# Image patch transformer with relative-position attention and gated multi-head attention

A Trainium2 kernel in raw Bass, and a series of changes to it. Each change is traced through the code, then its result is given.

The kernel runs 64 images through patch embedding, an 8-head attention block with relative-position scores, and a 12-head attention block whose heads are gated, with a residual projection at the end. Each turn but the shorter last one has 20 steps, one per head, and works on several images at once: it embeds one image while it runs the first block of another and the second block of the one before. The tensor engine fills two rotating PSUM banks in the fixed BANK_ORDER, 18 uses per bank and turn, and separate banks hold scores, transposed probabilities and contexts. The scalar and vector engines empty the banks, the pool engine scales probabilities and computes the inverse square roots, and the sync engine issues the DMAs. Semaphores alone order the engines: `s_q_full` and `s_q_free` count the bank uses, and further counters such as `s_score`, `s_exp`, `s_prob` and `s_pv` follow each head.

## The inputs

The reference program's inputs, by name, type and shape:

~~~text
x: float32 [64, 3, 224, 224]
L0_tok_W: float32 [192, 768]
L0_tok_b: float32 [192]
L0_tok_class_token: float32 [1, 192]
L0_tok_pos_embed: float32 [197, 192]
L0_attn_w_q: float32 [8, 192, 96]
L0_attn_w_k: float32 [8, 192, 96]
L0_attn_w_v: float32 [8, 192, 96]
L0_attn_w_o: float32 [8, 96, 192]
L0_attn_rel_emb: float32 [8, 199, 96, 1]
L0_ffn_qkv_w: float32 [192, 2304]
L0_ffn_qkv_b: float32 [2304]
L0_ffn_q_norm_w: float32 [64]
L0_ffn_q_norm_b: float32 [64]
L0_ffn_k_norm_w: float32 [64]
L0_ffn_k_norm_b: float32 [64]
L0_ffn_wg_w: float32 [192, 10]
L0_ffn_wg0_w: float32 [192, 2]
L0_ffn_wg1_w: float32 [192, 2]
L0_ffn_proj_w: float32 [768, 192]
L0_ffn_proj_b: float32 [192]
~~~

## The kernel

This version passes the check below. Parts that the changes do not touch are left out, as marked.

~~~python
from contextlib import ExitStack
import concourse.bass as bass
from concourse import mybir
ALU = mybir.AluOpType
ACT = mybir.ActivationFunctionType
AX = mybir.AxisListType
F32 = mybir.dt.float32
F32R = mybir.dt.float32r
IMAGES, CHANNELS, SIDE = 64, 3, 224
GRID = 14
PATCH = SIDE // GRID
DIM = 192
PATCHES = GRID * GRID
SEQ = PATCHES + 1
AH, AD = 8, 96
FH, FD = 12, 64
SHARED = 2
ROUTED = FH - SHARED
TOPK = 2
MAX_DIST = 100
LN_EPS = 1e-5
FLT_EPS = 1.1920929e-07
TILES = 2
HALF = PATCHES // TILES
ROWS = HALF + 1
COLS = TILES * ROWS
KEYS = (ROWS, HALF)
TILE_AT = (slice(0, ROWS), slice(ROWS, COLS))
PW = PATCH // 2
TOK_K = CHANNELS * PATCH
QK_W = 2 * FH * FD
V_W = FH * FD
GATES_W = 2 + SHARED + ROUTED
W1_W = 3 * AH * AD
W2_W = QK_W + V_W + GATES_W
CHUNK = 512
VCHUNK = 384
HEADS = AH + FH
AG, FG = AH // 2, FH // 2
LAG = 3
FILL = {
    0: [("qk2", 0, 1), ("qk2", 0, 2)], 1: [("qk2", 1, 0)], 2: [("qk2", 1, 1)], 3: [("qk2", 1, 2)],
    4: [("v2", 0, 1)], 5: [("v2", 1, 1)], 6: [("tok", 0)], 7: [("tok", 1)], 8: [("proj", 0)],
    9: [("v2", 0, 0)], 10: [("v2", 1, 0)], 11: [("x1t",)], 12: [("proj", 1)], 13: [("out", 0)], 14: [("out", 1)],
    15: [("v1", 0, 0)], 16: [("v1", 0, 1)], 17: [("x2t",), ("v1", 1, 0)], 18: [("v1", 1, 1)], 19: [("qk2", 0, 0)],
}
EARLY = [("qk2", 0, 0)]
PREP = {s: ("qk1", s + 1) for s in range(AH - 1)}
PREP |= {AH - 1 + 2 * j: ("ft", j) for j in range(FG)}
PREP[HEADS - 1] = ("qk1", 0)
BANK_ORDER = [u for s in range(HEADS) for u in FILL.get(s, []) + ([PREP[s]] if s in PREP else [])]
assert len(BANK_ORDER) % 2 == 0
BANK_USES = len(BANK_ORDER) // 2
BANK_USE = {name: n for n, name in enumerate(BANK_ORDER)}
V2_ORDER = [name[1:] for name in BANK_ORDER if name[0] == "v2"]
DVE_STEPS = 50
class Turn:
    def __init__(self, k, parity, half, att, ffn, tok, proj, before):
        self.k, self.p, self.half = k, parity, half
        self.att, self.ffn, self.tok, self.proj = att, ffn, tok, proj
        self.before = before
    def has(self, name):
        if name[0] in ("tok", "x1t", "v1") or name == ("qk1", 0):
            return self.tok
        if name[0] in ("qk1", "out", "x2t") or name in EARLY:
            return self.att
        return self.proj if name[0] == "proj" else self.ffn
    def head(self, g):
        if g < 0:
            return self.before.head(g + HEADS) if self.before else None
        return self.att if g < AH else self.ffn
def turns_before():
    t = Turn(-1, 1, 0, False, False, True, False, None)
    yield t
    t = Turn(0, 0, 0, True, False, True, False, t)
    yield t
    yield Turn(1, 1, 0, True, True, True, False, t)
def loop_turn(it, p):
    full = Turn(None, None, None, True, True, True, True, None)
    return Turn(it * 2 + (2 + p), p, it + 1, True, True, True, True, full)
LOOPS = (IMAGES - 4) // 2
def turns_after():
    t = Turn(None, None, None, True, True, True, True, None)
    for k in range(2 + 2 * LOOPS, IMAGES + 2):
        t = Turn(k, k % 2, k // 2, k < IMAGES, k <= IMAGES, k < IMAGES - 1, True, t)
        yield t
LAST_STEP = 12
def steps_of(t):
    last = isinstance(t.k, int) and t.k == IMAGES + 1
    return range(LAST_STEP + 1 if last else HEADS)
class Steps:
    def __init__(self, sem, base=0):
        self.sem, self.base, self.n = sem, base, 0
    def mark(self, ins):
        ins.then_inc(self.sem, 1)
        self.n += 1
    def value(self):
        return self.base + self.n
def vit_kernel(nc, x, tok_w, tok_b, cls, pos, w_q, w_k, w_v, w_o, rel_emb, qkv_w, qkv_b,
               qn_w, qn_b, kn_w, kn_b, wg, wg0, wg1, proj_w, proj_b, out):
    ext_w = 2 * (SEQ - 1) + 1
    dist_dram = nc.dram_tensor("dist_ext", (AH, SEQ, ext_w), F32, kind="Internal").ap()
    with ExitStack() as ctx:
        def sb(name, shape, dt=F32):
            return ctx.enter_context(nc.sbuf_tensor(name, shape, dt))
        def ps(name, shape):
            return ctx.enter_context(nc.psum_tensor(name, shape, F32))
        def sem(name):
            return ctx.enter_context(nc.semaphore(name))
# ... lines 110 to 207 left out
        s_pte = [sem("s_pte_act"), sem("s_pte_dve")]
        s_pv = sem("s_pv")
        s_ctx = sem("s_ctx")
        s_h1 = sem("s_h1")
        s_h1b = sem("s_h1b")
        s_qk2 = sem("s_qk2")
        s_sq = sem("s_sq")
        s_ss = sem("s_ss")
        s_qrstd = sem("s_qrstd")
        s_qn = sem("s_qn")
        s_v2 = sem("s_v2")
        s_glog = sem("s_glog")
        s_gexp = sem("s_gexp")
        s_ft = sem("s_ft")
        s_osb = sem("s_osb")
        s_out = [sem(f"s_out{p}") for p in range(2)]
        def ev(img, per_image, n):
            return img * per_image + n + 1
        def head_ev(t, g):
            return (t.k + 1) * HEADS + (g + 2)
        def pair_ev(t, u):
            return (t.k + 1) * (HEADS // 2) + (u + 2)
        def pass_over(eng, sem_, value):
            eng.wait_ge(sem_, value - 1)
            eng.sem_inc(sem_, 1)
        def q_bank(name):
            return bank_q[BANK_USE[name] % 2]
        def q_full(eng, t, name):
            n = BANK_USE[name]
            eng.wait_ge(s_q_full[n % 2], (t.k + 1) * BANK_USES + (n // 2 + 1))
        def q_wait_free(eng, t, name):
            n = BANK_USE[name]
            value = (t.k + 1) * BANK_USES + n // 2
            if not isinstance(value, int) or value > 0:
                eng.wait_ge(s_q_free[n % 2], value)
        def q_filled(ins, name):
            ins.then_inc(s_q_full[BANK_USE[name] % 2], 1)
        def q_free(eng, name, done, value):
            eng.wait_ge(done, value)
            eng.sem_inc(s_q_free[BANK_USE[name] % 2], 1)
        block = ctx.enter_context(nc.Block())
        x_rows = x.rearrange("n c (i r) w -> n c r i w", r=PATCH)
        N_MISC = 4 + 2 + 2 + 1 + 8 + 2 + AH + FG
        N_ZEROED = 3 + 7 + 4
        @block.sync
        def _(sp):
            def load_w1(dst_rows, src_rows):
                n = src_rows.stop - src_rows.start
                for k, w in enumerate((w_q, w_k, w_v)):
                    for dst, at in dst_rows:
                        o = dst[at:at + n, k * AH * AD:(k + 1) * AH * AD].rearrange("e (h d) -> e h d", h=AH)
                        sp.dma_start(o, w[:, src_rows, :].rearrange("h e d -> e h d")).then_inc(s_stage1, 16)
# ... lines 260 to 265 left out
            for t in range(TILES):
                sp.dma_start(posb[0:HALF, t, :], pos[1 + t * HALF:1 + (t + 1) * HALF, :]).then_inc(s_misc, 16)
                sp.dma_start(h0[0][0:HALF, t, :], row(tok_b).to_broadcast([HALF, DIM])).then_inc(s_misc, 16)
            sp.dma_start(posb[HALF:ROWS, 0, :], pos[0:1, :]).then_inc(s_misc, 16)
            sp.dma_start(h0[0][HALF:ROWS, 0, :], cls).then_inc(s_misc, 16)
            sp.dma_start(bqk[:, :], row(qkv_b[0:QK_W]).to_broadcast([ROWS, QK_W])).then_inc(s_misc, 16)
            sp.dma_start(bv[:, :], row(qkv_b[QK_W:QK_W + V_W]).to_broadcast([ROWS, V_W])).then_inc(s_misc, 16)
# ... lines 273 to 302 left out
            def load_x(img):
                for g in range(2):
                    for c in range(CHANNELS):
                        part = slice(g * TOK_K + c * PATCH, g * TOK_K + (c + 1) * PATCH)
                        w = SIDE - g * PW
                        src = x_rows[img, c, :, :, g * PW:SIDE] if isinstance(img, int) else \
                            x_rows[bass.ds(img, 1), c, :, :, g * PW:SIDE].rearrange("n r i w -> (n r) i w")
                        sp.dma_start(ximg[part, :, 0:w], src).then_inc(s_x, 16)
# ... lines 311 to 314 left out
            def turn(t):
                if t.proj:
                    img = t.k - 2
                    sp.wait_ge(s_osb, ev(img, TILES, 1) + 1)
                    at = (lambda a, b: out[img, a:b, :]) if isinstance(img, int) else \
                        (lambda a, b: out[bass.ds(img, 1), a:b, :].rearrange("n s e -> (n s) e"))
                    o = osb[t.p]
                    sp.dma_start(at(1, ROWS), o[0:HALF, 0, :]).then_inc(s_out[t.p], 16)
                    sp.dma_start(at(0, 1), o[HALF:ROWS, 0, :]).then_inc(s_out[t.p], 16)
                    sp.dma_start(at(ROWS, SEQ), o[0:HALF, 1, :]).then_inc(s_out[t.p], 16)
                if t.tok and not (isinstance(t.k, int) and t.k + 2 >= IMAGES):
                    q_full(sp, t, ("tok", 1))
                    load_x(t.k + 2)
# ... lines 328 to 337 left out
        def _(pe):
# ... lines 339 to 351 left out
            nc.tensor.transpose(bank_s[1][0:AH, 0:r1], rel_sum[0:r1, 1, :], ident[0:r1, 0:r1]).then_inc(s_rel_t, 1)
            def embed(bank, r):
                for w in range(PW):
                    cols = ximg[:, r * 7:(r + 1) * 7, :].rearrange("k i (j w) -> k i j w", w=PATCH)[:, :, :, w]
                    ins = nc.tensor.matmul(bank[0:HALF, 0:DIM], cols, wtok[:, w, :],
                                           start=(w == 0), stop=(w == PW - 1))
                return ins
            def transpose_x(bank, n):
                for t in range(TILES):
                    nc.tensor.transpose(bank[:, t * ROWS:(t + 1) * ROWS], xn[n][:, t, 0:128], ident[0:ROWS, 0:ROWS])
                    ins = nc.tensor.transpose(bank[:, COLS + t * ROWS:COLS + (t + 1) * ROWS],
                                              xn[n][:, t, 128:256], ident[0:ROWS, 0:ROWS])
                return ins
            def terms(n, w):
                hi_a, lo_a, hi_c, lo_c = w
                return [(xh[n][:, 0, :], lo_a), (xl[n][:, :], hi_a), (xh[n][:, 1, :], lo_c),
                        (xh[n][:, 1, :], hi_c), (xh[n][:, 0, :], hi_a)]
            def rows_by(bank_out, n, w, t, cols):
                tt = terms(n, w)
                for i, (a, b) in enumerate(tt):
                    ins = nc.tensor.matmul(bank_out, a[:, TILE_AT[t]], b[:, cols], start=(i == 0), stop=(i == len(tt) - 1))
                return ins
            pe.wait_ge(s_wtok_c, 16)
            def fill(t, name):
# ... lines 376 to 410 left out
                elif name[0] == "ft":
                    j = name[1]
                    for k in range(2):
                        for r in range(TILES):
                            if j == 0 and k == 0:
                                pe.wait_ge(s_qn, ev(t.k - 1, TILES, r))
                            a = k * V_W + j * 128
                            ins = nc.tensor.transpose(bank[:, k * COLS + r * ROWS:k * COLS + (r + 1) * ROWS],
# ... lines 419 to 434 left out
            def fill_or_pass(t, name):
                if t.has(name):
                    fill(t, name)
                else:
                    q_wait_free(pe, t, name)
                    pe.sem_inc(s_q_full[BANK_USE[name] % 2], 1)
                    pe.sem_inc(s_q_free[BANK_USE[name] % 2], 1)
            def score(t, g):
                if not t.head(g):
                    return pass_over(pe, s_score, head_ev(t, g))
                if AH > g - 2 >= 0 and t.att:
                    pe.wait_ge(s_logit, ev(t.k, AH, g - 2))
                else:
                    pe.wait_ge(s_exp, head_ev(t, g - 2))
                if g < AH:
                    pe.wait_ge(s_qkt, ev(t.k, AH, g))
                    q, k = qkt[g % 2][:, 0, :], qkt[g % 2][:, 1, :]
                else:
                    j = (g - AH) // 2
                    pe.wait_ge(s_ft, ev(t.k - 1, FG, j))
                    q, k = qz[j % 2][g % 2], kt[j % 2][:, :]
                for r in range(TILES):
                    ins = nc.tensor.matmul(bank_s[g % 2][0:ROWS, r * COLS:(r + 1) * COLS], q[:, TILE_AT[r]], k,
                                           start=True, stop=True)
                ins.then_inc(s_score, 1)
            def transpose_p(t, g):
                if t.head(g) is None:
                    return None
                if not t.head(g):
                    return pass_over(pe, s_pt, head_ev(t, g))
                pe.wait_ge(s_prob, head_ev(t, g))
                pe.wait_ge(s_pte[g % 2], pair_ev(t, g // 2 - 1))
                for kt_ in range(TILES):
# ... lines 468 to 472 left out
            def mix(t, g):
# ... lines 474 to 483 left out
                if gg < AH:
                    o, v = bank[0:AD, (g % 2) * COLS:(g % 2 + 1) * COLS], v1
                    cols = slice(gg * AD, (gg + 1) * AD)
                    if gg == 0:
                        pe.wait_ge(s_v1, ev(t.k, 4, 3))
                else:
                    f = gg - AH
                    o, v = bank[(f % 2) * 64:(f % 2) * 64 + 64, 0:COLS], v2
                    cols = slice(f * FD, (f + 1) * FD)
                    if f == 0:
                        pe.wait_ge(s_v2, ev(t.k - 1, 4, 3))
                for kt_ in range(TILES):
                    n = KEYS[kt_]
                    ins = nc.tensor.matmul(o, v[0:n, kt_, cols], probt[g % 2][0:n, kt_, :],
                                           start=(kt_ == 0), stop=(kt_ == 1))
                ins.then_inc(s_pv, 1)
            def turn(t):
                for s in steps_of(t):
                    for name in FILL.get(s, []):
                        fill_or_pass(t, name)
                    transpose_p(t, s - LAG)
                    mix(t, s - LAG - 1)
                    if s in PREP:
                        fill_or_pass(t, PREP[s])
                    score(t, s)
# ... lines 509 to 520 left out
        def _(act):
            def split_weights(tiles, first, n):
                for i, st in enumerate((stage_a, stage_c)):
                    act.wait_ge(s_staged, first + i + 1)
                    nc.scalar.activation(tiles[2 * i][:, :], st[:, 0:n], ACT.Copy).then_inc(s_whi, 1)
            act.wait_ge(s_wload, 32)
            for half in range(2):
                src = wtok_rows[:, half, :].rearrange("e (cr g w) -> e w g cr", g=2, w=PW)
# ... lines 529 to 532 left out
            for n in range(16):
                act.wait_ge(s_wtok_t, n + 1)
                half, w = n // PW, n % PW
                nc.scalar.activation(wtok[:, w, half * 96:(half + 1) * 96], bank_t[n % 2][0:96, 0:96],
                                     ACT.Copy).then_inc(s_wtok_c, 1)
            split_weights(w1, 0, W1_W)
            split_weights(w2, 2, W2_W)
            def split_hi(t, name, n):
                q_full(act, t, name)
                nc.scalar.activation(xh[n][:, :, :].rearrange("p a n -> p (a n)"), q_bank(name)[:, 0:2 * COLS],
                                     ACT.Copy).then_inc(s_xhi[n], 1)
            def v_copy(t, name):
                _, r, c = name
                q_full(act, t, name)
                if (r, c) == (0, 0):
                    act.wait_ge(s_pv, head_ev(t, AH - 1))
                nc.scalar.activation(v1[:, r, c * VCHUNK:(c + 1) * VCHUNK], q_bank(name)[0:ROWS, 0:VCHUNK],
                                     ACT.Copy).then_inc(s_v1, 1)
                q_free(act, name, s_v1, ev(t.k + 1, 4, r * 2 + c))
            def qk_copy(t, h):
                name = ("qk1", h)
                img = t.k + 1 if h == 0 else t.k
                q_full(act, t, name)
                act.wait_ge(s_score, head_ev(t, h - 2 if h >= 2 else AH - 1 if h == 0 else -1))
                nc.scalar.activation(qkt[h % 2][:, :, :].rearrange("p a n -> p (a n)"),
                                     q_bank(name)[0:AD, 0:2 * COLS], ACT.Copy).then_inc(s_qkt, 1)
                q_free(act, name, s_qkt, ev(img, AH, h))
            def turned(t, j):
                name = ("ft", j)
                q_full(act, t, name)
                act.wait_ge(s_score, head_ev(t, AH + 2 * (j - 2) + 1 if j >= 2 else -1))
                bank = q_bank(name)
                for a in range(2):
                    r = slice(64 * a, 64 * a + 64)
                    nc.scalar.activation(qz[j % 2][a][r, :], bank[r, 0:COLS], ACT.Identity,
                                         bias=aff[r, 1:2], scale=aff[r, 0:1])
                nc.scalar.activation(kt[j % 2][:, :], bank[:, COLS:2 * COLS], ACT.Identity,
                                     bias=aff[:, 3:4], scale=aff[:, 2:3]).then_inc(s_ft, 1)
                q_free(act, name, s_ft, ev(t.k - 1, FG, j))
            def exps(t, g):
                if not t.head(g):
                    return pass_over(act, s_exp, head_ev(t, g))
                act.wait_ge(s_max, head_ev(t, g))
                act.wait_ge(s_pt, head_ev(t, g - 4))
                for r in range(TILES):
                    a = logits[g % 2][:, r, 0:SEQ] if g < AH else bank_s[g % 2][0:ROWS, r * COLS:r * COLS + SEQ]
                    ins = nc.scalar.activation(prob[g % 4][:, r, 0:SEQ], a, ACT.Exp,
                                               bias=negmax[g % 4][:, r:r + 1],
                                               accum_out=psumr[g % 4][:, r:r + 1])
                ins.then_inc(s_exp, 1)
            def pt_copy(t, g):
                if g % 2 or t.head(g) is None:
                    return None
                if not t.head(g):
                    return pass_over(act, s_pte[0], pair_ev(t, g // 2))
                act.wait_ge(s_pt, head_ev(t, g))
                act.wait_ge(s_pv, head_ev(t, g - 2))
                nc.scalar.activation(probt[0][:, :, :].rearrange("p a n -> p (a n)"),
                                     bank_t[0][0:ROWS, 0:2 * COLS], ACT.Copy).then_inc(s_pte[0], 1)
            def ctx_copy(t, u):
                if t.head(2 * u) is None:
                    return None
                if not t.head(2 * u):
                    return pass_over(act, s_ctx, pair_ev(t, u))
                act.wait_ge(s_pv, head_ev(t, 2 * u + 1))
                uu = u % (HEADS // 2)
                if uu < AG:
                    nc.scalar.activation(ctx1[:, 2 * uu:2 * uu + 2, :].rearrange("p a n -> p (a n)"),
                                         bank_c[u % 2][0:AD, 0:2 * COLS], ACT.Copy).then_inc(s_ctx, 1)
                else:
                    nc.scalar.activation(ctx2[:, uu - AG, :], bank_c[u % 2][:, 0:COLS],
                                         ACT.Copy).then_inc(s_ctx, 1)
            def squares(t, r):
                act.wait_ge(s_qk2, ev(t.k - 1, 6, r * 3 + 2))
                if r == 1:
                    act.wait_ge(s_ss, ev(t.k - 1, TILES, 0))
                nc.scalar.activation(sq[:, :], qk2[:, r, :], ACT.Square).then_inc(s_sq, 1)
            def turn(t):
                for s in steps_of(t):
                    if s % 2 == 0:
                        ctx_copy(t, (s - LAG - 3) // 2)
                    for name in FILL.get(s, []):
                        if name[0] == "x1t" and t.tok:
                            split_hi(t, name, 0)
                        if name[0] == "x2t" and t.att:
                            split_hi(t, name, 1)
                        if name[0] == "v1" and t.tok:
                            v_copy(t, name)
                    pt_copy(t, s - LAG)
                    if s in PREP and t.has(PREP[s]):
                        kind, n = PREP[s]
                        (qk_copy if kind == "qk1" else turned)(t, n)
                    exps(t, s)
                    if t.ffn and s in (1, 3):
                        squares(t, s // 2)
                    if t.ffn and s == 6:
                        act.wait_ge(s_glog, t.k)
                        nc.scalar.activation(gexp[:, :, 0:GATES_W], glog[:, :, 0:GATES_W],
                                             ACT.Exp).then_inc(s_gexp, 1)
            for s in (s_exp, s_pte[0], s_ctx):
                act.sem_inc(s, 1)
            for t in turns_before():
                turn(t)
            with act.Fori(0, LOOPS) as it:
                for p in range(2):
                    turn(loop_turn(it, p))
# ... lines 639 to 641 left out
        def _(dve):
            chain = Steps(s_dve)
            def step(ins):
                chain.mark(ins)
                return ins
            def ready(apart=False):
                dve.wait_ge(s_dve, chain.value())
                if apart:
                    dve.sem_inc(s_apart, 1)
# ... lines 651 to 672 left out
            for st in (stage_a, stage_c):
                nc.vector.tensor_scalar(st[:, 0:AH * AD], st[:, 0:AH * AD], float(AD) ** -0.5, None,
                                        ALU.mult).then_inc(s_staged, 1)
            def split_weights(tiles, first, n):
                for i, st in enumerate((stage_a, stage_c)):
                    dve.wait_ge(s_whi, first + i + 1)
                    for half in range(2):
                        cols = slice(half * (n // 2), (half + 1) * (n // 2))
                        nc.vector.tensor_tensor(tiles[2 * i + 1][:, cols], st[:, cols],
                                                tiles[2 * i][:, cols].bitcast(F32), ALU.subtract).then_inc(s_wlo, 1)
# ... lines 683 to 703 left out
            def statistics(h, n):
                for r in range(TILES):
                    step(nc.vector.bn_stats(bn[n][:, r, :], h[:, r, :]))
                ready(apart=True)
                for r in range(TILES):
                    step(nc.vector.bn_aggr(mv[n][:, r, :], bn[n][:, r, :]))
                ready()
                nc.vector.tensor_scalar(var[n][:, :], mv[n][:, :, 1], LN_EPS, None, ALU.add).then_inc(s_var[n], 1)
            def normalise(h, n, img):
                dve.wait_ge(s_rstd[n], img + 1)
                for r in range(TILES):
                    step(nc.vector.tensor_scalar(xn[n][:, r, 0:DIM], h[:, r, :], mv[n][:, r, 0:1],
                                                 rstd[n][:, r:r + 1], ALU.subtract, ALU.mult))
                ready()
                nc.vector.tensor_copy(xn[n][:, :, DIM:], xn[n][:, :, 128:DIM]).then_inc(s_xn[n], 1)
            def split_lo(t, name, n, img):
                dve.wait_ge(s_xhi[n], img + 1)
                bank = q_bank(name)
                step(nc.vector.tensor_tensor(xl[n][:, :], bank[:, 0:COLS], xh[n][:, 0, :].bitcast(F32), ALU.subtract))
                nc.vector.tensor_tensor(xh[n][64:128, 1, :], bank[64:128, COLS:2 * COLS],
                                        xh[n][64:128, 1, :].bitcast(F32), ALU.subtract).then_inc(s_xlo[n], 1)
                q_free(dve, name, s_xlo[n], img + 1)
            def by_tile(bank, rows, n):
                return bank[0:rows, 0:TILES * n].rearrange("p (t e) -> p t e", t=TILES)
            two = lambda a: a[:, :, 0:4].rearrange("p t (s n) -> p t s n", s=2)
            b2 = lambda a: a[:, :, 0:2].unsqueeze(3).to_broadcast([ROWS, TILES, 2, 2])
            b10 = lambda a: a.to_broadcast([ROWS, TILES, ROUTED])
            def add_bias(t, name):
                kind, r, c = name
                q_full(dve, t, name)
                if kind == "qk2":
                    img = t.k if name in EARLY else t.k - 1
                    cols, done, n = slice(c * CHUNK, (c + 1) * CHUNK), s_qk2, ev(img, 6, r * 3 + c)
                    nc.vector.tensor_tensor(qk2[:, r, cols], q_bank(name)[0:ROWS, :], bqk[:, cols],
                                            ALU.add).then_inc(s_qk2, 1)
                else:
                    cols, done, n = slice(c * VCHUNK, (c + 1) * VCHUNK), s_v2, ev(t.k - 1, 4, V2_ORDER.index((r, c)))
                    if (r, c) == V2_ORDER[0]:
                        dve.wait_ge(s_pv, head_ev(t, -1))
                    nc.vector.tensor_tensor(v2[:, r, cols], q_bank(name)[0:ROWS, 0:VCHUNK], bv[:, cols],
                                            ALU.add).then_inc(s_v2, 1)
                    if c == 1:
                        step(nc.vector.tensor_copy(glog[:, r, 0:GATES_W], q_bank(name)[0:ROWS, VCHUNK:VCHUNK + GATES_W]))
                        ready()
                q_free(dve, name, done, n)
            def variance(t, r):
                dve.wait_ge(s_sq, ev(t.k - 1, TILES, r))
                nc.vector.reduce_sum(ss[:, r, :], sq[:, :].rearrange("p (h d) -> p h d", d=FD),
                                     AX.X).then_inc(s_ss, 1)
                dve.wait_ge(s_ss, ev(t.k - 1, TILES, r))
                nc.vector.tensor_scalar(ss[:, r, :], ss[:, r, :], 1.0 / FD, LN_EPS, ALU.mult,
                                        ALU.add).then_inc(s_qvar, 1)
            def normalise_qk(t, r):
                dve.wait_ge(s_qrstd, ev(t.k - 1, TILES, r))
                view = qk2[:, r, :].rearrange("p (h d) -> p h d", d=FD)
                nc.vector.tensor_tensor(view, view, ss[:, r, :].unsqueeze(2).to_broadcast([ROWS, 2 * FH, FD]),
                                        ALU.mult).then_inc(s_qn, 1)
            def gate_logits(t):
                lg = glog
                step(nc.vector.tensor_reduce(gmax[:, :, 0:2], two(lg), AX.X, ALU.max))
                step(nc.vector.tensor_reduce(gmax[:, :, 2:3], lg[:, :, 4:14], AX.X, ALU.max))
                ready()
                step(nc.vector.tensor_tensor(two(lg), two(lg), b2(gmax), ALU.subtract))
                ready()
                nc.vector.tensor_tensor(lg[:, :, 4:14], lg[:, :, 4:14], b10(gmax[:, :, 2:3]),
                                        ALU.subtract).then_inc(s_glog, 1)
            def gates(t):
                dve.wait_ge(s_gexp, t.k)
                ge = gexp
                step(nc.vector.tensor_reduce(gsum[:, :, 0:2], two(ge), AX.X, ALU.add))
                step(nc.vector.tensor_reduce(gsum[:, :, 2:3], ge[:, :, 4:14], AX.X, ALU.add))
                ready()
                step(nc.vector.reciprocal(gsum[:, :, :], gsum[:, :, :]))
                ready()
                step(nc.vector.tensor_tensor(two(glog), two(ge), b2(gsum), ALU.mult))
                step(nc.vector.tensor_tensor(ge[:, :, 4:14], ge[:, :, 4:14], b10(gsum[:, :, 2:3]), ALU.mult))
                ready(apart=True)
                for r in range(TILES):
                    step(nc.vector.max(gtop[:, r, :], ge[:, r, 4:14]))
                ready()
                step(nc.vector.memset(gtop[:, :, TOPK:], -1.0))
                ready(apart=True)
                for r in range(TILES):
                    step(nc.vector.match_replace(gcut[:, r, :], gtop[:, r, :], ge[:, r, 4:20], -2.0))
                ready()
                step(nc.vector.scalar_tensor_tensor(out=gsel[:, :, :], in0=gcut[:, :, 0:ROUTED], scalar=-1.5,
                                                    in1=ge[:, :, 4:14], op0=ALU.is_lt, op1=ALU.mult))
                ready()
                step(nc.vector.tensor_reduce(gden[:, :], gsel[:, :, :], AX.X, ALU.add))
                ready()
                step(nc.vector.tensor_scalar(gden[:, :], gden[:, :], FLT_EPS, None, ALU.max))
                ready()
                step(nc.vector.reciprocal(gden[:, :], gden[:, :]))
                ready()
                step(nc.vector.scalar_tensor_tensor(out=gden[:, :], in0=gden[:, :], scalar=2.0 * TOPK,
                                                    in1=glog[:, :, 1], op0=ALU.mult, op1=ALU.mult))
                step(nc.vector.scalar_tensor_tensor(out=gate[:, :, 0:SHARED], in0=glog[:, :, 2:4],
                                                    scalar=2.0 * SHARED,
                                                    in1=glog[:, :, 0:1].to_broadcast([ROWS, TILES, SHARED]),
                                                    op0=ALU.mult, op1=ALU.mult))
                ready()
                step(nc.vector.tensor_tensor(gate[:, :, SHARED:], gsel[:, :, :],
                                             gden[:, :].unsqueeze(2).to_broadcast([ROWS, TILES, ROUTED]),
                                             ALU.mult))
                ready()
            def maxes(t, g):
                if not t.head(g):
                    return pass_over(dve, s_max, head_ev(t, g))
                dve.wait_ge(s_score, head_ev(t, g))
                bank = bank_s[g % 2]
                nm = negmax[g % 4]
                if g < AH:
                    dve.wait_ge(s_exp, head_ev(t, g - 2))
                    dve.sem_inc(s_apart, 1)
                    for r in range(TILES):
                        ins = nc.vector.tensor_tensor_reduce(
                            logits[g % 2][:, r, 0:SEQ], bank[0:ROWS, r * COLS:r * COLS + SEQ],
                            dist[:, r, g, 0:SEQ], 1.0, -3.0e38, ALU.add, ALU.max, nm[:, 2 + r:3 + r])
                    ins.then_inc(s_logit, 1)
                    dve.wait_ge(s_logit, ev(t.k, AH, g))
                    nc.vector.tensor_scalar(nm[:, 0:TILES], nm[:, 2:4], -1.0, None, ALU.mult).then_inc(s_max, 1)
                else:
                    dve.wait_ge(s_exp, head_ev(t, g - 4))
                    nc.vector.tensor_reduce(nm[:, 0:TILES], bank[0:ROWS, 0:2 * COLS]
                                            .rearrange("p (t k) -> p t k", t=TILES)[:, :, 0:SEQ],
                                            AX.X, ALU.max, negate=True).then_inc(s_max, 1)
            def recip(t, g):
                if t.head(g) is None:
                    return None
                if not t.head(g):
                    return pass_over(dve, s_rec, head_ev(t, g))
                dve.wait_ge(s_exp, head_ev(t, g))
                dve.wait_ge(s_prob, head_ev(t, g - 4))
                if g % HEADS < AH:
                    nc.vector.reciprocal(rec[g % 4][:, :], psumr[g % 4][:, :]).then_inc(s_rec, 1)
                else:
                    step(nc.vector.reciprocal(psumr[g % 4][:, :], psumr[g % 4][:, :]))
                    ready()
                    nc.vector.tensor_tensor(rec[g % 4][:, :], psumr[g % 4][:, :], gate[:, :, g % HEADS - AH],
                                            ALU.mult).then_inc(s_rec, 1)
            def pt_copy(t, g):
                if g % 2 == 0 or t.head(g) is None:
                    return None
                if not t.head(g):
                    return pass_over(dve, s_pte[1], pair_ev(t, g // 2))
                dve.wait_ge(s_pt, head_ev(t, g))
                dve.wait_ge(s_pv, head_ev(t, g - 2))
                nc.vector.tensor_copy(probt[1][:, :, :].rearrange("p a n -> p (a n)"),
                                      bank_t[1][0:ROWS, 0:2 * COLS]).then_inc(s_pte[1], 1)
            def new_h(t, r):
                q_full(dve, t, ("tok", r))
                step(nc.vector.tensor_tensor(h0[1 - t.p][0:HALF, r, :], q_bank(("tok", r))[0:HALF, 0:DIM],
                                             posb[0:HALF, r, :], ALU.add))
                q_free(dve, ("tok", r), s_dve, chain.value())
                if r == 1:
                    statistics(h0[1 - t.p], 0)
            def attended(t, r):
                q_full(dve, t, ("out", r))
                if r == 0 and not (isinstance(t.k, int) and t.k == 0):
                    dve.wait_ge(s_h1b, t.k)
                nc.vector.tensor_tensor(h1[:, r, :], q_bank(("out", r))[0:ROWS, 0:DIM], h0[t.p][:, r, :],
                                        ALU.add).then_inc(s_h1, 1)
                q_free(dve, ("out", r), s_h1, ev(t.k, TILES, r))
                if r == 1:
                    statistics(h1, 1)
            def output(t, r):
                q_full(dve, t, ("proj", r))
                if r == 0:
                    dve.wait_ge(s_out[t.p], (t.half - 1) * 48 + 16)
                    dve.wait_ge(s_h1b, t.k - 1)
                nc.vector.tensor_tensor(osb[t.p][:, r, :], q_bank(("proj", r))[0:ROWS, 0:DIM], h1b[t.p][:, r, :],
                                        ALU.add).then_inc(s_osb, 1)
                q_free(dve, ("proj", r), s_osb, ev(t.k - 2, TILES, r) + 1)
            def turn(t):
                for s in steps_of(t):
                    for name in FILL.get(s, []):
                        if name[0] in ("qk2", "v2") and t.has(name):
                            add_bias(t, name)
                        if name[0] == "proj" and t.proj:
                            output(t, name[1])
                        if name[0] == "tok" and t.tok:
                            new_h(t, name[1])
                        if name[0] == "out" and t.att:
                            attended(t, name[1])
                    if t.tok:
                        if s == 10:
                            normalise(h0[1 - t.p], 0, t.k + 1)
                        if s == 11:
                            split_lo(t, ("x1t",), 0, t.k + 1)
                    if t.att:
                        if s == 16:
                            normalise(h1, 1, t.k)
                        if s == 17:
                            split_lo(t, ("x2t",), 1, t.k)
                    pt_copy(t, s - LAG)
                    recip(t, s - 1)
                    maxes(t, s)
                    if t.ffn:
                        if s in (2, 4):
                            variance(t, s // 2 - 1)
                        if s in (5, 6):
                            normalise_qk(t, s - 5)
                        if s == 5:
                            gate_logits(t)
                        if s == 7:
                            gates(t)
            for s in (s_max, s_rec, s_pte[1], s_osb):
                dve.sem_inc(s, 1)
            for t in turns_before():
                turn(t)
            base = chain.n
            with dve.Fori(0, LOOPS) as it:
                for p in range(2):
                    chain.base, chain.n = base + (it * 2 + p) * DVE_STEPS, 0
                    turn(loop_turn(it, p))
# ... lines 919 to 923 left out
        def _(pool):
# ... lines 925 to 935 left out
            pool.wait_ge(s_ident, N_ZEROED)
            def rsqrt(ready, value, done, a, b, n):
                pool.wait_ge(ready, value)
                nc.gpsimd.tensor_tensor(b, a, eps_pow[0:ROWS, 0:n], ALU.pow).then_inc(done, 1)
            def scale(t, g):
                if t.head(g) is None:
                    return None
                if not t.head(g):
                    return pass_over(pool, s_prob, head_ev(t, g))
                pool.wait_ge(s_rec, head_ev(t, g))
                pr = prob[g % 4][:, :, 0:SEQ]
                nc.gpsimd.tensor_tensor(pr, pr, rec[g % 4][:, :].unsqueeze(2).to_broadcast([ROWS, TILES, SEQ]),
                                        ALU.mult).then_inc(s_prob, 1)
            def turn(t):
                for s in steps_of(t):
                    scale(t, s - 1)
                    if s in (2, 4) and t.ffn:
                        r = s // 2 - 1
                        rsqrt(s_qvar, ev(t.k - 1, TILES, r), s_qrstd, ss[:, r, :], ss[:, r, :], 2 * FH)
                    if s == 8 and t.tok:
                        rsqrt(s_var[0], t.k + 2, s_rstd[0], var[0][:, :], rstd[0][:, :], TILES)
                    if s == 14 and t.att:
                        rsqrt(s_var[1], t.k + 1, s_rstd[1], var[1][:, :], rstd[1][:, :], TILES)
                        pool.wait_ge(s_h1, ev(t.k, TILES, 1))
                        if t.proj:
                            pool.wait_ge(s_osb, ev(t.k - 2, TILES, 1) + 1)
                        nc.gpsimd.tensor_tensor(h1b[t.p][:, :, :], h1[:, :, :],
                                                bproj[:, :].unsqueeze(1).to_broadcast([ROWS, TILES, DIM]),
                                                ALU.add).then_inc(s_h1b, 1)
            pool.sem_inc(s_prob, 1)
            for t in turns_before():
                turn(t)
# ... lines 968 to 972 left out
_INS = ["x", "L0_tok_W", "L0_tok_b", "L0_tok_class_token", "L0_tok_pos_embed", "L0_attn_w_q", "L0_attn_w_k",
# ... lines 974 to 976 left out
_OUTS = [((IMAGES, SEQ, DIM), "float32")]
def kernel(**inputs):
# ... lines 979 to 984 left out
    for name in _INS:
        a = _np.ascontiguousarray(inputs[name])
        arrays[f"in_{name}_dram"] = a
        args.append(nc.dram_tensor(f"in_{name}_dram", a.shape, _mybir.dt.from_np(a.dtype), kind="ExternalInput").ap())
    for i, (shape, dtype) in enumerate(_OUTS):
        dt = _mybir.dt.from_np(_np.dtype(dtype))
        args.append(nc.dram_tensor(f"out_{i}_dram", shape, dt, kind="ExternalOutput").ap())
# ... lines 992 to 996 left out
~~~

## The check

Each version is built for the chip and then run in the instruction-level simulator with its race detector on. The run must end, and the outputs must be finite and agree with the reference within bounds. A version can fail by a data race (a PSUM bank conflict among them), a semaphore race, a deadlock, NaN or inf, wrong values, a read of memory that it has not written, or a refusal by the build. The simulator fills memory that was never written with NaN and refuses most reads of bytes that still belong to an earlier tile.

## Change 1, to the kernel above

~~~diff
--- before.py
+++ after.py
@@ -41,13 +41,13 @@
 FILL = {
     0: [("qk2", 0, 1), ("qk2", 0, 2)], 1: [("qk2", 1, 0)], 2: [("qk2", 1, 1)], 3: [("qk2", 1, 2)],
     4: [("v2", 0, 1)], 5: [("v2", 1, 1)], 6: [("tok", 0)], 7: [("tok", 1)], 8: [("proj", 0)],
-    9: [("v2", 0, 0)], 10: [("v2", 1, 0)], 11: [("x1t",)], 12: [("proj", 1)], 13: [("out", 0)], 14: [("out", 1)],
-    15: [("v1", 0, 0)], 16: [("v1", 0, 1)], 17: [("x2t",), ("v1", 1, 0)], 18: [("v1", 1, 1)], 19: [("qk2", 0, 0)],
+    9: [("v2", 0, 0)], 10: [("v2", 1, 0)], 12: [("proj", 1)], 13: [("out", 0)], 14: [("out", 1)],
+    15: [("v1", 0, 0)], 16: [("v1", 0, 1)], 17: [("v1", 1, 0)], 18: [("v1", 1, 1)], 19: [("qk2", 0, 0)],
 }
 EARLY = [("qk2", 0, 0)]
 PREP = {s: ("qk1", s + 1) for s in range(AH - 1)}
 PREP |= {AH - 1 + 2 * j: ("ft", j) for j in range(FG)}
-PREP[HEADS - 1] = ("qk1", 0)
+PREP |= {10: ("x1t",), 16: ("x2t",), HEADS - 1: ("qk1", 0)}
 BANK_ORDER = [u for s in range(HEADS) for u in FILL.get(s, []) + ([PREP[s]] if s in PREP else [])]
 assert len(BANK_ORDER) % 2 == 0
 BANK_USES = len(BANK_ORDER) // 2
@@ -219,6 +219,7 @@
         s_glog = sem("s_glog")
         s_gexp = sem("s_gexp")
         s_ft = sem("s_ft")
+        s_fk = sem("s_fk")
         s_osb = sem("s_osb")
         s_out = [sem(f"s_out{p}") for p in range(2)]
         def ev(img, per_image, n):
@@ -451,7 +452,7 @@
                     q, k = qkt[g % 2][:, 0, :], qkt[g % 2][:, 1, :]
                 else:
                     j = (g - AH) // 2
-                    pe.wait_ge(s_ft, ev(t.k - 1, FG, j))
+                    pe.wait_ge(s_fk, ev(t.k - 1, FG, j))
                     q, k = qz[j % 2][g % 2], kt[j % 2][:, :]
                 for r in range(TILES):
                     ins = nc.tensor.matmul(bank_s[g % 2][0:ROWS, r * COLS:(r + 1) * COLS], q[:, TILE_AT[r]], k,
@@ -541,14 +542,6 @@
                 q_full(act, t, name)
                 nc.scalar.activation(xh[n][:, :, :].rearrange("p a n -> p (a n)"), q_bank(name)[:, 0:2 * COLS],
                                      ACT.Copy).then_inc(s_xhi[n], 1)
-            def v_copy(t, name):
-                _, r, c = name
-                q_full(act, t, name)
-                if (r, c) == (0, 0):
-                    act.wait_ge(s_pv, head_ev(t, AH - 1))
-                nc.scalar.activation(v1[:, r, c * VCHUNK:(c + 1) * VCHUNK], q_bank(name)[0:ROWS, 0:VCHUNK],
-                                     ACT.Copy).then_inc(s_v1, 1)
-                q_free(act, name, s_v1, ev(t.k + 1, 4, r * 2 + c))
             def qk_copy(t, h):
                 name = ("qk1", h)
                 img = t.k + 1 if h == 0 else t.k
@@ -611,17 +604,15 @@
                 for s in steps_of(t):
                     if s % 2 == 0:
                         ctx_copy(t, (s - LAG - 3) // 2)
-                    for name in FILL.get(s, []):
-                        if name[0] == "x1t" and t.tok:
-                            split_hi(t, name, 0)
-                        if name[0] == "x2t" and t.att:
-                            split_hi(t, name, 1)
-                        if name[0] == "v1" and t.tok:
-                            v_copy(t, name)
                     pt_copy(t, s - LAG)
                     if s in PREP and t.has(PREP[s]):
-                        kind, n = PREP[s]
-                        (qk_copy if kind == "qk1" else turned)(t, n)
+                        name = PREP[s]
+                        if name[0] == "qk1":
+                            qk_copy(t, name[1])
+                        elif name[0] == "ft":
+                            turned(t, name[1])
+                        else:
+                            split_hi(t, name, 0 if name[0] == "x1t" else 1)
                     exps(t, s)
                     if t.ffn and s in (1, 3):
                         squares(t, s // 2)
@@ -746,6 +737,21 @@
                         step(nc.vector.tensor_copy(glog[:, r, 0:GATES_W], q_bank(name)[0:ROWS, VCHUNK:VCHUNK + GATES_W]))
                         ready()
                 q_free(dve, name, done, n)
+            def v_copy(t, name):
+                _, r, c = name
+                q_full(dve, t, name)
+                if (r, c) == (0, 0):
+                    dve.wait_ge(s_pv, head_ev(t, AH - 1))
+                nc.vector.tensor_copy(v1[:, r, c * VCHUNK:(c + 1) * VCHUNK],
+                                      q_bank(name)[0:ROWS, 0:VCHUNK]).then_inc(s_v1, 1)
+                q_free(dve, name, s_v1, ev(t.k + 1, 4, r * 2 + c))
+            def turned_keys(t, j):
+                name = ("ft", j)
+                dve.wait_ge(s_ft, ev(t.k - 1, FG, j))
+                dve.wait_ge(s_score, head_ev(t, AH + 2 * (j - 2) + 1 if j >= 2 else -1))
+                nc.vector.tensor_scalar(kt[j % 2][:, :], q_bank(name)[:, COLS:2 * COLS], aff[:, 2:3], aff[:, 3:4],
+                                        ALU.mult, ALU.add).then_inc(s_fk, 1)
+                q_free(dve, name, s_fk, ev(t.k - 1, FG, j))
             def variance(t, r):
                 dve.wait_ge(s_sq, ev(t.k - 1, TILES, r))
                 nc.vector.reduce_sum(ss[:, r, :], sq[:, :].rearrange("p (h d) -> p h d", d=FD),
@@ -885,20 +891,24 @@
                             new_h(t, name[1])
                         if name[0] == "out" and t.att:
                             attended(t, name[1])
-                    if t.tok:
-                        if s == 10:
-                            normalise(h0[1 - t.p], 0, t.k + 1)
-                        if s == 11:
-                            split_lo(t, ("x1t",), 0, t.k + 1)
-                    if t.att:
-                        if s == 16:
-                            normalise(h1, 1, t.k)
-                        if s == 17:
-                            split_lo(t, ("x2t",), 1, t.k)
+                        if name[0] == "v1" and t.tok:
+                            v_copy(t, name)
+                    if s == 10 and t.tok:
+                        normalise(h0[1 - t.p], 0, t.k + 1)
+                    if s == 16 and t.att:
+                        normalise(h1, 1, t.k)
                     pt_copy(t, s - LAG)
                     recip(t, s - 1)
+                    if s in PREP and t.has(PREP[s]):
+                        name = PREP[s]
+                        if name[0] == "x1t":
+                            split_lo(t, name, 0, t.k + 1)
+                        if name[0] == "x2t":
+                            split_lo(t, name, 1, t.k)
                     maxes(t, s)
                     if t.ffn:
+                        if s in PREP and PREP[s][0] == "ft":
+                            turned_keys(t, PREP[s][1])
                         if s in (2, 4):
                             variance(t, s // 2 - 1)
                         if s in (5, 6):
~~~

The change moves the "x1t" and "x2t" fills into PREP, moves v_copy from the scalar to the vector engine, and adds turned_keys, a vector step that writes kt and signals s_fk, on which score now waits. Two things are to be checked: whether s_q_free is raised once per "ft" use, after its last reader, and whether split_hi and split_lo meet the moved fills without a wait cycle.

`turned` still ends with `q_free(act, name, s_ft, ev(t.k - 1, FG, j))`, and the new `turned_keys` ends with `q_free(dve, name, s_fk, ev(t.k - 1, FG, j))`. Both add 1 to the same `s_q_free`. In turn 1, ("ft", 0) has place 16 in BANK_ORDER, on bank 0. It is filled when that count stands at 36 + 8 = 44. The next use, ("v2", 0, 0) at place 18, gets the value 36 + 9 = 45 from `q_wait_free`.

The scalar engine takes the count to 45 as soon as `s_ft` is up. The vector engine waits for that same `s_ft`, only then reads `q_bank(name)[:, COLS:2 * COLS]`, and makes it 46. Either raise meets 45, so the tensor engine may refill the bank while the keys are still being read.

The moved fills keep places 21 and 30. `normalise` stands ahead of `split_lo` in the vector engine's steps 10 and 16, `split_hi` needs only the fill, and `score(t, s)` comes behind it. No circle forms there; the version breaks on the doubled raise.

Verdict: it fails with a semaphore race.

Result: the version failed with a semaphore race.

~~~text
SemaphoreRace: PE (I-1244) waits for semaphore $121 s_q_free0 >= 45, which can be met by Activation (I-4882) (incremented it to 45) and also by DVE (I-6949) (incremented it to 46): on hardware the wait may pass after either.
~~~

## Change 2, to the kernel above

~~~diff
--- before.py
+++ after.py
@@ -41,13 +41,13 @@
 FILL = {
     0: [("qk2", 0, 1), ("qk2", 0, 2)], 1: [("qk2", 1, 0)], 2: [("qk2", 1, 1)], 3: [("qk2", 1, 2)],
     4: [("v2", 0, 1)], 5: [("v2", 1, 1)], 6: [("tok", 0)], 7: [("tok", 1)], 8: [("proj", 0)],
-    9: [("v2", 0, 0)], 10: [("v2", 1, 0)], 11: [("x1t",)], 12: [("proj", 1)], 13: [("out", 0)], 14: [("out", 1)],
-    15: [("v1", 0, 0)], 16: [("v1", 0, 1)], 17: [("x2t",), ("v1", 1, 0)], 18: [("v1", 1, 1)], 19: [("qk2", 0, 0)],
+    9: [("v2", 0, 0)], 10: [("v2", 1, 0)], 12: [("proj", 1)], 13: [("out", 0)], 14: [("out", 1)],
+    15: [("v1", 0, 0)], 16: [("v1", 0, 1)], 17: [("v1", 1, 0)], 18: [("v1", 1, 1)], 19: [("qk2", 0, 0)],
 }
 EARLY = [("qk2", 0, 0)]
 PREP = {s: ("qk1", s + 1) for s in range(AH - 1)}
 PREP |= {AH - 1 + 2 * j: ("ft", j) for j in range(FG)}
-PREP[HEADS - 1] = ("qk1", 0)
+PREP |= {10: ("x1t",), 16: ("x2t",), HEADS - 1: ("qk1", 0)}
 BANK_ORDER = [u for s in range(HEADS) for u in FILL.get(s, []) + ([PREP[s]] if s in PREP else [])]
 assert len(BANK_ORDER) % 2 == 0
 BANK_USES = len(BANK_ORDER) // 2
@@ -219,6 +219,7 @@
         s_glog = sem("s_glog")
         s_gexp = sem("s_gexp")
         s_ft = sem("s_ft")
+        s_fk = sem("s_fk")
         s_osb = sem("s_osb")
         s_out = [sem(f"s_out{p}") for p in range(2)]
         def ev(img, per_image, n):
@@ -451,7 +452,7 @@
                     q, k = qkt[g % 2][:, 0, :], qkt[g % 2][:, 1, :]
                 else:
                     j = (g - AH) // 2
-                    pe.wait_ge(s_ft, ev(t.k - 1, FG, j))
+                    pe.wait_ge(s_fk, ev(t.k - 1, FG, j))
                     q, k = qz[j % 2][g % 2], kt[j % 2][:, :]
                 for r in range(TILES):
                     ins = nc.tensor.matmul(bank_s[g % 2][0:ROWS, r * COLS:(r + 1) * COLS], q[:, TILE_AT[r]], k,
@@ -564,11 +565,9 @@
                 bank = q_bank(name)
                 for a in range(2):
                     r = slice(64 * a, 64 * a + 64)
-                    nc.scalar.activation(qz[j % 2][a][r, :], bank[r, 0:COLS], ACT.Identity,
-                                         bias=aff[r, 1:2], scale=aff[r, 0:1])
-                nc.scalar.activation(kt[j % 2][:, :], bank[:, COLS:2 * COLS], ACT.Identity,
-                                     bias=aff[:, 3:4], scale=aff[:, 2:3]).then_inc(s_ft, 1)
-                q_free(act, name, s_ft, ev(t.k - 1, FG, j))
+                    ins = nc.scalar.activation(qz[j % 2][a][r, :], bank[r, 0:COLS], ACT.Identity,
+                                               bias=aff[r, 1:2], scale=aff[r, 0:1])
+                ins.then_inc(s_ft, 1)
             def exps(t, g):
                 if not t.head(g):
                     return pass_over(act, s_exp, head_ev(t, g))
@@ -611,17 +610,15 @@
                 for s in steps_of(t):
                     if s % 2 == 0:
                         ctx_copy(t, (s - LAG - 3) // 2)
-                    for name in FILL.get(s, []):
-                        if name[0] == "x1t" and t.tok:
-                            split_hi(t, name, 0)
-                        if name[0] == "x2t" and t.att:
-                            split_hi(t, name, 1)
-                        if name[0] == "v1" and t.tok:
-                            v_copy(t, name)
                     pt_copy(t, s - LAG)
                     if s in PREP and t.has(PREP[s]):
-                        kind, n = PREP[s]
-                        (qk_copy if kind == "qk1" else turned)(t, n)
+                        name = PREP[s]
+                        if name[0] == "qk1":
+                            qk_copy(t, name[1])
+                        elif name[0] == "ft":
+                            turned(t, name[1])
+                        else:
+                            split_hi(t, name, 0 if name[0] == "x1t" else 1)
                     exps(t, s)
                     if t.ffn and s in (1, 3):
                         squares(t, s // 2)
@@ -746,6 +743,21 @@
                         step(nc.vector.tensor_copy(glog[:, r, 0:GATES_W], q_bank(name)[0:ROWS, VCHUNK:VCHUNK + GATES_W]))
                         ready()
                 q_free(dve, name, done, n)
+            def v_copy(t, name):
+                _, r, c = name
+                q_full(dve, t, name)
+                if (r, c) == (0, 0):
+                    dve.wait_ge(s_pv, head_ev(t, AH - 1))
+                nc.vector.tensor_copy(v1[:, r, c * VCHUNK:(c + 1) * VCHUNK],
+                                      q_bank(name)[0:ROWS, 0:VCHUNK]).then_inc(s_v1, 1)
+                q_free(dve, name, s_v1, ev(t.k + 1, 4, r * 2 + c))
+            def turned_keys(t, j):
+                name = ("ft", j)
+                dve.wait_ge(s_ft, ev(t.k - 1, FG, j))
+                dve.wait_ge(s_score, head_ev(t, AH + 2 * (j - 2) + 1 if j >= 2 else -1))
+                nc.vector.tensor_scalar(kt[j % 2][:, :], q_bank(name)[:, COLS:2 * COLS], aff[:, 2:3], aff[:, 3:4],
+                                        ALU.mult, ALU.add).then_inc(s_fk, 1)
+                q_free(dve, name, s_fk, ev(t.k - 1, FG, j))
             def variance(t, r):
                 dve.wait_ge(s_sq, ev(t.k - 1, TILES, r))
                 nc.vector.reduce_sum(ss[:, r, :], sq[:, :].rearrange("p (h d) -> p h d", d=FD),
@@ -885,20 +897,24 @@
                             new_h(t, name[1])
                         if name[0] == "out" and t.att:
                             attended(t, name[1])
-                    if t.tok:
-                        if s == 10:
-                            normalise(h0[1 - t.p], 0, t.k + 1)
-                        if s == 11:
-                            split_lo(t, ("x1t",), 0, t.k + 1)
-                    if t.att:
-                        if s == 16:
-                            normalise(h1, 1, t.k)
-                        if s == 17:
-                            split_lo(t, ("x2t",), 1, t.k)
+                        if name[0] == "v1" and t.tok:
+                            v_copy(t, name)
+                    if s == 10 and t.tok:
+                        normalise(h0[1 - t.p], 0, t.k + 1)
+                    if s == 16 and t.att:
+                        normalise(h1, 1, t.k)
                     pt_copy(t, s - LAG)
                     recip(t, s - 1)
+                    if s in PREP and t.has(PREP[s]):
+                        name = PREP[s]
+                        if name[0] == "x1t":
+                            split_lo(t, name, 0, t.k + 1)
+                        if name[0] == "x2t":
+                            split_lo(t, name, 1, t.k)
                     maxes(t, s)
                     if t.ffn:
+                        if s in PREP and PREP[s][0] == "ft":
+                            turned_keys(t, PREP[s][1])
                         if s in (2, 4):
                             variance(t, s // 2 - 1)
                         if s in (5, 6):
~~~

The change moves the "x1t" and "x2t" fills into PREP, runs v_copy on the vector engine, and splits the "ft" work so that turned writes qz and turned_keys writes kt, signalling s_fk. Two things are to be checked: whether all engines reach the moved fills in an order free of wait cycles, and whether s_fk alone guarantees score that both qz and kt are written.

BANK_ORDER keeps ("x1t",) at place 21 and ("x2t",) at 30, filled now in steps 10 and 16 behind `mix`. `normalise` in vector step 10 needs pool step 8's rsqrt, whose `s_var[0]` comes from `new_h` in vector step 7. `split_hi` needs the fill, `split_lo` needs `s_xhi`, and `maxes(t, s)` needs the score issued after the fill. Bank 1's previous use, ("ft", 1), is freed at the end of vector step 9; the `maxes` in front of that needs score 9, which needs `s_fk` from vector step 7. For ("x2t",) the statistics and the rsqrt fall in step 14, and ("ft", 4) is freed in vector step 15. Every wait looks back, so there is no circle.

`turned` raises `s_ft` on its second qz activation, and the scalar queue is strict FIFO. `turned_keys` waits for `s_ft` at the same `ev(t.k - 1, FG, j)`, then writes kt with `.then_inc(s_fk, 1)`. A score that has seen `s_fk` therefore has qz and kt. The same chain keeps the two bank reads apart and puts the only `q_free` after both.

Verdict: it passes the check.

Result: the version passed the check.

## Change 3, on top of change 2

~~~diff
--- before.py
+++ after.py
@@ -542,14 +542,6 @@
                 q_full(act, t, name)
                 nc.scalar.activation(xh[n][:, :, :].rearrange("p a n -> p (a n)"), q_bank(name)[:, 0:2 * COLS],
                                      ACT.Copy).then_inc(s_xhi[n], 1)
-            def v_copy(t, name):
-                _, r, c = name
-                q_full(act, t, name)
-                if (r, c) == (0, 0):
-                    act.wait_ge(s_pv, head_ev(t, AH - 1))
-                nc.scalar.activation(v1[:, r, c * VCHUNK:(c + 1) * VCHUNK], q_bank(name)[0:ROWS, 0:VCHUNK],
-                                     ACT.Copy).then_inc(s_v1, 1)
-                q_free(act, name, s_v1, ev(t.k + 1, 4, r * 2 + c))
             def qk_copy(t, h):
                 name = ("qk1", h)
                 img = t.k + 1 if h == 0 else t.k
@@ -779,7 +771,7 @@
                 ready()
                 nc.vector.tensor_tensor(lg[:, :, 4:14], lg[:, :, 4:14], b10(gmax[:, :, 2:3]),
                                         ALU.subtract).then_inc(s_glog, 1)
-            def gates(t):
+            def gates_select(t):
                 dve.wait_ge(s_gexp, t.k)
                 ge = gexp
                 step(nc.vector.tensor_reduce(gsum[:, :, 0:2], two(ge), AX.X, ALU.add))
@@ -800,6 +792,7 @@
                 ready()
                 step(nc.vector.scalar_tensor_tensor(out=gsel[:, :, :], in0=gcut[:, :, 0:ROUTED], scalar=-1.5,
                                                     in1=ge[:, :, 4:14], op0=ALU.is_lt, op1=ALU.mult))
+            def gates_scale(t):
                 ready()
                 step(nc.vector.tensor_reduce(gden[:, :], gsel[:, :, :], AX.X, ALU.add))
                 ready()
@@ -899,9 +892,9 @@
                             attended(t, name[1])
                         if name[0] == "v1" and t.tok:
                             v_copy(t, name)
-                    if s == 10 and t.tok:
+                    if s == 9 and t.tok:
                         normalise(h0[1 - t.p], 0, t.k + 1)
-                    if s == 16 and t.att:
+                    if s == 15 and t.att:
                         normalise(h1, 1, t.k)
                     pt_copy(t, s - LAG)
                     recip(t, s - 1)
@@ -922,7 +915,9 @@
                         if s == 5:
                             gate_logits(t)
                         if s == 7:
-                            gates(t)
+                            gates_select(t)
+                        if s == 8:
+                            gates_scale(t)
             for s in (s_max, s_rec, s_pte[1], s_osb):
                 dve.sem_inc(s, 1)
             for t in turns_before():
~~~

The change deletes the scalar engine's uncalled v_copy, splits gates into gates_select and gates_scale one step apart, and calls each normalise one step earlier. Two things are to be checked: whether s_rstd can reach its awaited value without the pool engine needing a later vector step, and whether gsel is complete before gates_scale reads it and gate before recip reads it.

`new_h` for ("tok", 1) runs `statistics` in vector step 7 and so raises `s_var[0]`. Pool step 8 first runs `scale(t, 7)`, whose `s_rec` comes from `recip(t, 7)` in vector step 8, and then the rsqrt. `normalise` in vector step 9 stands behind both sources. For h1, `attended` on ("out", 1) and `recip(t, 13)` are in vector step 14, pool step 14 issues the rsqrt, and `normalise` follows in vector step 15. The old xn was already transposed: the preceding turn's `split_lo` waited for `s_xhi`, which follows that fill. Neither wait needs a later vector step.

`gates_select` ends by marking the gsel write with `step`, and `gates_scale` opens with `ready()`, which waits for `chain.value()`, all marks so far. Its closing `ready()` covers gate. `recip` first reads gate for head 8, called in vector step 9; head 7 in step 8 takes the other branch. The 17 marks are split 11 and 6, so DVE_STEPS stays 50. The deleted scalar `v_copy` had no caller.

Verdict: it passes the check.

Result: the version passed the check.

## Change 4, on top of change 3

~~~diff
--- before.py
+++ after.py
@@ -452,7 +452,7 @@
                     q, k = qkt[g % 2][:, 0, :], qkt[g % 2][:, 1, :]
                 else:
                     j = (g - AH) // 2
-                    pe.wait_ge(s_fk, ev(t.k - 1, FG, j))
+                    pe.wait_ge(s_ft, ev(t.k - 1, FG, j))
                     q, k = qz[j % 2][g % 2], kt[j % 2][:, :]
                 for r in range(TILES):
                     ins = nc.tensor.matmul(bank_s[g % 2][0:ROWS, r * COLS:(r + 1) * COLS], q[:, TILE_AT[r]], k,
@@ -959,14 +959,15 @@
                                         ALU.mult).then_inc(s_prob, 1)
             def turn(t):
                 for s in steps_of(t):
+                    if s == 8 and t.tok:
+                        rsqrt(s_var[0], t.k + 2, s_rstd[0], var[0][:, :], rstd[0][:, :], TILES)
+                    if s == 14 and t.att:
+                        rsqrt(s_var[1], t.k + 1, s_rstd[1], var[1][:, :], rstd[1][:, :], TILES)
                     scale(t, s - 1)
                     if s in (2, 4) and t.ffn:
                         r = s // 2 - 1
                         rsqrt(s_qvar, ev(t.k - 1, TILES, r), s_qrstd, ss[:, r, :], ss[:, r, :], 2 * FH)
-                    if s == 8 and t.tok:
-                        rsqrt(s_var[0], t.k + 2, s_rstd[0], var[0][:, :], rstd[0][:, :], TILES)
-                    if s == 14 and t.att:
-                        rsqrt(s_var[1], t.k + 1, s_rstd[1], var[1][:, :], rstd[1][:, :], TILES)
+                    if s == 18 and t.att:
                         pool.wait_ge(s_h1, ev(t.k, TILES, 1))
                         if t.proj:
                             pool.wait_ge(s_osb, ev(t.k - 2, TILES, 1) + 1)
~~~

The change makes score wait on s_ft in place of s_fk, puts the s_var-driven rsqrt calls ahead of scale within their pool steps, and moves the h1b addition to step 18. Two things are to be checked: whether the early rsqrt calls wait on nothing that depends on the scale behind them, and whether the awaited semaphore covers the writes of both qz and kt.

Pool step 8 now waits for `s_var[0]` before `scale(t, 7)`. That semaphore is raised from `new_h` at the start of vector step 7, behind a fill that the tensor engine issues ahead of `transpose_p(t, 4)`, so head 7's probabilities play no part. In pool step 14 the wait is for `s_var[1]` from `attended` in vector step 14, whose ("out", 1) fill stands ahead of `transpose_p(t, 11)`. It does not need `scale(t, 13)`. The early rsqrt calls are safe.

`turned` raises `s_ft` after writing only the two qz halves. The sole writer of kt is `turned_keys`, which itself waits for `s_ft` and reports on `s_fk`, a semaphore that nobody outside it awaits now. In turn 1, `turned_keys(t, 0)` stands behind `maxes(t, 7)` in vector step 7. The tensor engine reaches head 8 with `s_logit` for head 6 and `s_ft` at 1, both obtainable before that write. Its matmul takes `kt[j % 2][:, :]` with j = 0. This is the first "ft" use of all, so kt[0] has never been written.

Verdict: it reads memory that it has not written, or goes out of bounds.

Result: the version read memory that it had not written, or went out of bounds.

~~~text
RuntimeError: Attempt to read data for sbuf tensor kt0 (id: 71) accessed memory that's uninitialized
~~~

## Change 5, on top of change 3

~~~diff
--- before.py
+++ after.py
@@ -959,14 +959,15 @@
                                         ALU.mult).then_inc(s_prob, 1)
             def turn(t):
                 for s in steps_of(t):
+                    if s == 8 and t.tok:
+                        rsqrt(s_var[0], t.k + 2, s_rstd[0], var[0][:, :], rstd[0][:, :], TILES)
+                    if s == 14 and t.att:
+                        rsqrt(s_var[1], t.k + 1, s_rstd[1], var[1][:, :], rstd[1][:, :], TILES)
                     scale(t, s - 1)
                     if s in (2, 4) and t.ffn:
                         r = s // 2 - 1
                         rsqrt(s_qvar, ev(t.k - 1, TILES, r), s_qrstd, ss[:, r, :], ss[:, r, :], 2 * FH)
-                    if s == 8 and t.tok:
-                        rsqrt(s_var[0], t.k + 2, s_rstd[0], var[0][:, :], rstd[0][:, :], TILES)
-                    if s == 14 and t.att:
-                        rsqrt(s_var[1], t.k + 1, s_rstd[1], var[1][:, :], rstd[1][:, :], TILES)
+                    if s == 18 and t.att:
                         pool.wait_ge(s_h1, ev(t.k, TILES, 1))
                         if t.proj:
                             pool.wait_ge(s_osb, ev(t.k - 2, TILES, 1) + 1)
~~~

The change puts the rsqrt calls that wait on s_var ahead of scale in pool steps 8 and 14, and moves the h1b addition from step 14 to step 18. Two things are to be checked: whether statistics can raise s_var without the scale now queued behind rsqrt, and whether h1b is still written after output has read its old contents and before attended overwrites h1.

`s_var[0]` comes from `statistics` inside `new_h` for ("tok", 1), at the head of vector step 7. The tensor engine issues that fill before `transpose_p(t, 4)`, so it needs no probability of head 7, which pool step 8 now scales behind the rsqrt. `s_var[1]` comes from `attended` on ("out", 1) in vector step 14. Its fill precedes `transpose_p(t, 11)`, while the scale now behind the rsqrt is head 13's. Both waits can be met without the instruction queued after them. The rsqrt touches var and rstd, the scale prob and rec, so swapping them exchanges no data.

The h1b addition in step 18 still waits for `s_h1` at `ev(t.k, TILES, 1)`, raised in vector step 14, and for `s_osb` from `output` in step 12, which read the old `h1b[t.p]`. It then raises `s_h1b` to k + 1. The next turn's `attended` waits for exactly that count, `dve.wait_ge(s_h1b, t.k)`, in step 13 before overwriting h1. `output` two turns on waits for the same count.

Verdict: it passes the check.

Result: the version passed the check.
